# Start-up order of the first layer's row tiles on the tensor and scalar engines

A Trainium2 kernel in raw Bass, reviewed for correctness before it was run.

## The reference

~~~python
import numpy as np
import jax
import jax.numpy as jnp
def _softmax(x, axis=-1):
    return jax.nn.softmax(x, axis=axis)
def _gelu(x):
    return jax.nn.gelu(x, approximate=True)
def _silu(x):
    return jax.nn.silu(x)
def _sigmoid(x):
    return jax.nn.sigmoid(x)
def _layernorm(x, axis=-1, eps=1e-05):
    m = jnp.mean(x, axis=axis, keepdims=True)
    v = jnp.var(x, axis=axis, keepdims=True)
    return (x - m) / jnp.sqrt(v + eps)
def _scatter_add(tgt, idx, src, axis=0):
    return tgt.at[idx].add(src)
def _segment_sum(src, seg, n):
    return jax.ops.segment_sum(src, seg, n)
kernel_name = 'mk_adj_resnorm_d2_adj_r2_54deed'
def setup_inputs(seed: int=0):
    np.random.seed(seed)
    _w = jnp.asarray
    def _rec_inputs():
        import jax
        import jax.numpy as jnp
        _gk = jax.random.key(seed)
        x = 4.136e-05 + 0.9999 * jax.random.normal(jax.random.fold_in(_gk, 1), (4096, 256), jnp.float32)
        _a = jax.random.bernoulli(jax.random.fold_in(_gk, 2), 0.000976562, (4096, 4096))
        _a = jnp.logical_or(_a, jnp.swapaxes(_a, -1, -2))
        _a = jnp.logical_or(_a, jnp.eye(4096, dtype=bool))
        _af = _a.astype(jnp.float32)
        adj = _af
        return (x, adj)
    x, adj = _rec_inputs()
    def _L0_gnn_setup():
        import jax, jax.numpy as jnp
        import numpy as np
        N = 8192
        D_IN = 256
        D_OUT = 256
        AVG_DEG = 32.0
        key = jax.random.key(seed)
        k1, k2, k3, k4 = jax.random.split(key, 4)
        p = AVG_DEG / N
        adjacency = (jax.random.uniform(k1, (N, N)) < p).astype(jnp.float32)
        adjacency = jnp.maximum(adjacency, adjacency.T)
        node_degree = jnp.sum(adjacency, axis=1, keepdims=True) + 1.0
        x = jax.random.normal(k2, (N, D_IN), dtype=jnp.float32)
        W = jax.random.normal(k3, (D_IN, D_OUT), dtype=jnp.float32) * (1.0 / np.sqrt(D_IN))
        b = jax.random.normal(k4, (D_OUT,), dtype=jnp.float32) * 0.01
        return {'x': x, 'adjacency': adjacency, 'node_degree': node_degree, 'W': W, 'b': b}
    _L0_gnn_all = _L0_gnn_setup()
    _L0_gnn_in = {k: v for k, v in _L0_gnn_all.items() if k in ('W', 'b')}
    del _L0_gnn_all
    def _L1_gnn_setup():
        import jax, jax.numpy as jnp
        import numpy as np
        N = 3072
        D_IN = 256
        D_OUT = 256
        DENSITY = 0.005
        key = jax.random.key(seed)
        ks = jax.random.split(key, 12)
        x = jax.random.normal(ks[0], (N, D_IN), dtype=jnp.float32)
        adj_a = (jax.random.uniform(ks[1], (N, N)) < DENSITY).astype(jnp.float32)
        adj_b = (jax.random.uniform(ks[2], (N, N)) < DENSITY).astype(jnp.float32)
        W_sa = jax.random.normal(ks[3], (D_IN, D_OUT), dtype=jnp.float32) * (1.414 / np.sqrt(D_IN + D_OUT))
        a_sa = jax.random.normal(ks[4], (1, 2 * D_OUT), dtype=jnp.float32) * (1.414 / np.sqrt(1 + 2 * D_OUT))
        stdv = 1.0 / np.sqrt(D_OUT)
        W_gcnb = jax.random.uniform(ks[5], (D_IN, D_OUT), minval=-stdv, maxval=stdv, dtype=jnp.float32)
        b_gcnb = jax.random.uniform(ks[6], (D_OUT,), minval=-stdv, maxval=stdv, dtype=jnp.float32)
        s = 1.0 / np.sqrt(2 * D_IN)
        Wa = jax.random.uniform(ks[7], (1, 2 * D_IN), minval=-s, maxval=s, dtype=jnp.float32)
        ba = jax.random.uniform(ks[8], (1,), minval=-s, maxval=s, dtype=jnp.float32)
        Wb = jax.random.uniform(ks[9], (1, 2 * D_IN), minval=-s, maxval=s, dtype=jnp.float32)
        bb = jax.random.uniform(ks[10], (1,), minval=-s, maxval=s, dtype=jnp.float32)
        return {'x': x, 'adj_a': adj_a, 'adj_b': adj_b, 'W_sa': W_sa, 'a_sa': a_sa, 'W_gcnb': W_gcnb, 'b_gcnb': b_gcnb, 'Wa': Wa, 'ba': ba, 'Wb': Wb, 'bb': bb}
    _L1_gnn_all = _L1_gnn_setup()
    _L1_gnn_in = {k: v for k, v in _L1_gnn_all.items() if k in ('W_sa', 'a_sa', 'W_gcnb', 'b_gcnb', 'Wa', 'ba', 'Wb', 'bb')}
    del _L1_gnn_all
    return {'x': x, 'adj': adj, 'L0_gnn_W': _L0_gnn_in['W'], 'L0_gnn_b': _L0_gnn_in['b'], 'L1_gnn_W_sa': _L1_gnn_in['W_sa'], 'L1_gnn_a_sa': _L1_gnn_in['a_sa'], 'L1_gnn_W_gcnb': _L1_gnn_in['W_gcnb'], 'L1_gnn_b_gcnb': _L1_gnn_in['b_gcnb'], 'L1_gnn_Wa': _L1_gnn_in['Wa'], 'L1_gnn_ba': _L1_gnn_in['ba'], 'L1_gnn_Wb': _L1_gnn_in['Wb'], 'L1_gnn_bb': _L1_gnn_in['bb']}
def reference(x, adj, L0_gnn_W, L0_gnn_b, L1_gnn_W_sa, L1_gnn_a_sa, L1_gnn_W_gcnb, L1_gnn_b_gcnb, L1_gnn_Wa, L1_gnn_ba, L1_gnn_Wb, L1_gnn_bb):
    import jax
    import jax.numpy as jnp
    def _L0_gnn_ref(x, adjacency, node_degree, W, b):
        import jax, jax.numpy as jnp
        import numpy as np
        N = 8192
        D_IN = 256
        D_OUT = 256
        AVG_DEG = 32.0
        n = adjacency.shape[0]
        a_hat = adjacency + jnp.eye(n, dtype=adjacency.dtype)
        dinv = jax.lax.rsqrt(node_degree)
        a_norm = dinv * a_hat * dinv
        pooled = a_norm @ x + x
        return jax.nn.relu(pooled @ W + b)
    def _L1_gnn_ref(x, adj_a, adj_b, W_sa, a_sa, W_gcnb, b_gcnb, Wa, ba, Wb, bb):
        import jax, jax.numpy as jnp
        import numpy as np
        N = 3072
        D_IN = 256
        D_OUT = 256
        DENSITY = 0.005
        type_sum_a = adj_a @ x
        type_sum_b = adj_b @ x
        attn_a = jax.nn.sigmoid(jnp.concatenate([type_sum_a, x], axis=1) @ Wa.T + ba)
        attn_b = jax.nn.sigmoid(jnp.concatenate([type_sum_b, x], axis=1) @ Wb.T + bb)
        h = x @ W_sa
        Hd = h.shape[1]
        s_left = h @ a_sa[0, :Hd]
        s_right = h @ a_sa[0, Hd:]
        scores = s_left[:, None] + s_right[None, :]
        e = jnp.where(adj_a != 0, jnp.exp(-jax.nn.leaky_relu(scores, 0.01)), 0.0)
        attn = e / (jnp.sum(e, axis=1, keepdims=True) + 1e-05)
        x_a = attn @ h
        x_b = adj_b @ (x @ W_gcnb) + b_gcnb
        return jax.nn.sigmoid(attn_a * x_a + attn_b * x_b)
    deg = jnp.maximum((adj != 0).astype(jnp.float32).sum(-1), 1.0)
    x = _layernorm(x + _L0_gnn_ref(x, adj, deg[..., None], L0_gnn_W, L0_gnn_b), axis=-1)
    x = _layernorm(x + _L1_gnn_ref(x, adj, adj, L1_gnn_W_sa, L1_gnn_a_sa, L1_gnn_W_gcnb, L1_gnn_b_gcnb, L1_gnn_Wa, L1_gnn_ba, L1_gnn_Wb, L1_gnn_bb), axis=-1)
    return x
_drawn_inputs = setup_inputs
def setup_inputs(seed=0):
    import zlib
    import numpy as np
    out = dict(_drawn_inputs(seed))
    spreads = {}
    factors = {'L0_gnn_b': 8.0, 'L1_gnn_a_sa': 2.972, 'L1_gnn_b_gcnb': 8.0}
    for name, (base, spread) in spreads.items():
        noise = np.random.default_rng([zlib.crc32(name.encode()), seed]).standard_normal(out[name].shape)
        drawn = base * np.exp(spread * noise) if base else spread * noise
        out[name] = jnp.asarray(drawn.astype(out[name].dtype))
    for name, factor in factors.items():
        out[name] = (out[name] * factor).astype(out[name].dtype)
    return out
~~~

## The kernel before

This version passed the check below.

Parts that the change does not touch are left out, as marked.

~~~python
from contextlib import ExitStack
import concourse.bass as bass
from concourse import mybir
ALU = mybir.AluOpType
ACT = mybir.ActivationFunctionType
F32 = mybir.dt.float32
F32R = mybir.dt.float32r
U8 = mybir.dt.uint8
P = 128
CHUNK = 512
TPB = CHUNK // P
PACK = 4
EPS_NORM = 1e-5
EPS_SUM = 1e-5
SLOPE = 0.01
ZERO = 48.0
SLOTS = 6
XS_SLOTS = 2
EM_SLOTS = 4
EH_SLOTS = 4
AF_SLOTS = 4
AHEAD = 4
LOGITS, GATES, GATED, TANH, RESIDUAL, NORMED = 5, 6, 7, 8, 9, 11
UNROLL = 8
EPI = [2, 8, 14, 20]
# ... lines 26 to 28 left out
GATED_LINKS = 4
def two_layer_graph_kernel(nc, x, adj, W0, b0, Wsa, asa, Wg, bg, Wa, ba, Wb, bb, out):
    N, D = x.shape
    NT = N // P
    NB = N // CHUNK
    NG = NT // PACK
    KC = D // P
    QUARTER = N // 4
    SPILL = NB - SLOTS
    UNITS = 4
    JU = NT // UNITS
    x1_dram = nc.dram_tensor("x1_parts", [N, 2 * D], F32, kind="Internal").ap()
    sl_dram = nc.dram_tensor("s_left", [N, 1], F32, kind="Internal").ap()
    sr_dram = nc.dram_tensor("s_right", [N, 1], F32, kind="Internal").ap()
    spill_dram = nc.dram_tensor("adj_spill", [SPILL, P, NG * CHUNK], F32, kind="Internal").ap()
    with ExitStack() as ctx:
# ... lines 45 to 57 left out
        def sem(name):
            return ctx.enter_context(nc.semaphore(name))
# ... lines 60 to 80 left out
        VB = keep("VB", [P, 4, D], F32)
# ... lines 82 to 118 left out
        DG = D + 2
# ... lines 120 to 126 left out
        bgB = keep("bgB", [P, D], F32)
        late = a_adjw + 3 * NG * CHUNK * mybir.dt.size(F32)
        Wsa_0, _, at = sb("Wsa_0", [P, KC, D], F32, at=late)
        aB, _, at = sb("aB", [P, 2, D], F32, at=at)
        diag, _, at = sb("diag", [P, 4, P], F32, at=at)
        ones, _, _ = sb("ones", [P, P], F32, at=at)
        bank = [ctx.enter_context(nc.psum_tensor(f"bank{i}", [P, CHUNK], F32)) for i in range(8)]
# ... lines 134 to 138 left out
        DEN = D + 4
# ... lines 140 to 207 left out
        def tile_of(m):
            first = SLOTS * TPB
            if isinstance(m, int) and m < NT - first:
                return first + m
            return m - (NT - first)
        def slot_of(s):
            if isinstance(s, int) and s < SPILL:
                return SLOTS - SPILL + s
            return s - SPILL
# ... lines 217 to 220 left out
        EARLY = ((0, NG - SPILL - 2), (NG - SPILL, NG))
        LATE = (NG - SPILL - 2, NG - SPILL)
        LATE_STEP = (NG - 2) * PACK - 8
        def there(m):
            return not isinstance(m, int) or 0 <= m < NT
        def flat(ap):
# ... lines 227 to 229 left out
        def _(sp):
# ... lines 231 to 272 left out
            def stream(m, t):
                if there(m):
                    raw_in(m)
                if there(m - 6):
                    tile_out(m - 6, t % 2)
                if there(m - 2):
                    tile_in(m - 2, (t - 2) % 4)
                for k in range(SPILL):
                    if isinstance(m, int) and m == TPB * (k + 1) + 2:
                        spill(k)
            for m in range(2, (SPILL + 2) * TPB):
# ... lines 284 to 338 left out
            def block_streams(p, k):
                g0 = p * NG + NG
                for T in range(NG):
                    xs_in(g0 + T, T)
                    if T == 2 and k is not None:
                        back(k)
                    for t in range(TPB):
                        if T == (0 if t < 2 else (EPI[t - 2] + RESIDUAL) // PACK + 1):
                            xe_in(p * TPB + t, t % 2)
                        if T == min((EPI[t] + NORMED) // PACK + 1, NG - 1):
                            res_out(p * TPB + t, t % 2)
            for p in range(SPILL):
                block_streams(p, p)
            with sp.Fori(SPILL, NB - 1) as p:
                block_streams(p, None)
            last = (NB - 1) * TPB
            for t in range(TPB):
                xe_in(last + t, t % 2)
            for t in range(TPB):
                res_out(last + t, t % 2)
            for i in range(2):
                sp.wait_ge(s_out[i], 16 * NT // 2)
        @block.gpsimd
        def _(pool):
            pool.memset(ident[:, :], 0.0).then_inc(s_const, 1)
            pool.memset(ones[:, :], 1.0).then_inc(s_const, 1)
            for c, v in enumerate((-0.5, -1.0, EPS_NORM, 1.0)):
                pool.memset(consts[:, c:c + 1], v).then_inc(s_const, 1)
            pool.wait_ge(s_const, 6)
            pool.affine_select(out=ident[:, :], in_=ident[:, :], compare_op=ALU.not_equal, fill=1.0,
                               base=0, pattern=[[-1, P]], channel_multiplier=1).then_inc(s_const, 1)
            def degrees(m, t):
                i, d = t % 2, degs[:, t % 2, :]
                def link(ins, k):
                    ins.then_inc(s_rdeg, 1)
                    pool.wait_ge(s_rdeg, 5 * m + k)
                pool.wait_ge(s_conv, 4 * m + 4)
                after(pool, s_pl, 2 * (m - 3))
                link(pool.tensor_tensor(d[:, 0:2], degq[:, i, 0:2], degq[:, i, 2:4], ALU.add), 1)
                link(pool.tensor_tensor(d[:, 2:3], d[:, 0:1], d[:, 1:2], ALU.add), 2)
                past(pool)
                link(pool.tensor_scalar(d[:, 3:4], d[:, 2:3], -ZERO * N, 1.0, ALU.add, ALU.max), 3)
                link(pool.tensor_tensor(rdeg[:, t, 0:1], d[:, 3:4], consts[:, 1:2], ALU.pow), 4)
                pool.tensor_tensor(rdeg[:, t, 1:2], rdeg[:, t, 0:1], consts[:, 3:4], ALU.add).then_inc(s_rdeg, 1)
            def norm_scale(i, seen, value, done, count):
                pool.wait_ge(seen, value)
                pool.tensor_tensor(vare[:, i:i + 1], mv[:, i, 1:2], consts[:, 2:3], ALU.add).then_inc(done, 1)
                pool.wait_ge(done, 2 * count + 1)
                pool.tensor_tensor(rstd[:, i:i + 1], vare[:, i:i + 1], consts[:, 0:1], ALU.pow).then_inc(done, 1)
            def tile(m, t):
                if there(m):
                    degrees(m, t)
                if there(m - 3):
                    norm_scale((t - 3) % 2, s_c0, TILE0 * (m - 3) + AGGR0, s_rstd0, m - 3)
            for m in range(TPB):
                tile(m, m)
            with pool.Fori(1, NB) as s:
                for t in range(TPB):
                    tile(s * TPB + t, t)
            tile(NT, 0)
            def sum_step(n, k):
                if k == 0:
                    return
                pool.wait_ge(s_em, n + 1)
                if k > 1:
                    pool.wait_ge(s_rs, n)
                if k == 1:
                    after(pool, s_rs, n - 1)
                    pool.tensor_tensor(acc_first[:, :], em[:, 0, :], em[:, 1, :], ALU.add).then_inc(s_rs, 2)
                elif k < UNROLL:
                    pool.tensor_tensor(acc_first[:, :], acc_first[:, :], em[:, k % EM_SLOTS, :], ALU.add)\
                        .then_inc(s_rs, 1)
                elif k == UNROLL:
                    pool.tensor_tensor(acc[:, :], acc_first[:, :], em[:, 0, :], ALU.add).then_inc(s_rs, 1)
                else:
                    pool.tensor_tensor(acc[:, :], acc[:, :], em[:, k % EM_SLOTS, :], ALU.add).then_inc(s_rs, 1)
            pool.wait_ge(s_mm, UNITS * NT)
            for k in range(NT):
                sum_step(k, k)
                if k in (3, 6):
                    tile(NT + k // 3, k // 3)
            with pool.Fori(0, NB - 1) as p:
                for k in range(NT):
                    if k == UNROLL:
                        pool.wait_ge(s_denp, p + 1)
                    sum_step(p * NT + NT + k, k)
                    for t in range(TPB):
                        if k == EPI[t] + RESIDUAL:
                            norm_scale(t % 2, s_mv, p * TPB + t + 1, s_rstd1, p * TPB + t)
            for t in range(TPB):
                nt = (NB - 1) * TPB + t
                norm_scale(t % 2, s_mv, nt + 1, s_rstd1, nt)
        @block.scalar
        def _(act):
            def to_bytes(m, t, q):
                act.wait_ge(s_raw[q], 16 * m + 16)
                if q == 0:
                    after(act, s_turn, 2 * m - 2)
                    after(act, s_rdeg, 5 * m - 5)
                past(act)
                act.activation(rowb[:, t % 2, q * QUARTER:(q + 1) * QUARTER], raw[:, q, :], ACT.Copy,
                               bias=ZERO, accum_out=degq[:, t % 2, q:q + 1]).then_inc(s_conv, 1)
            def copy_words(m, slot, t, h):
                act.wait_ge(s_turn, 2 * m + h + 1)
                act.copy(adjw[:, bass.ds(slot, 1), h * NG // 2:(h + 1) * NG // 2, t * P:(t + 1) * P]
                         .rearrange("p a g i -> p (a g) i"),
                         turned[h][:, :].rearrange("p (g i) -> p g i", i=P)).then_inc(s_word, 1)
            def own_x(m, t):
                act.wait_ge(s_in[t], 4 * (m - t) + 16)
                act.wait_ge(s_rdeg, 5 * m + 5)
                after(act, s_tp, m)
                past(act)
                act.activation(pl[:, :], xres[:, t, :], ACT.Copy, scale=rdeg[:, t, 1:2]).then_inc(s_xr, 1)
            def pooled_high(m):
                act.wait_ge(s_tp, m + 1)
                after(act, s_y, m)
                act.copy(pT_hi[:, :], pT_ps[:, 0:D]).then_inc(s_pth, 1)
            def tile(m, t, prev):
                late = not isinstance(m, int) or m > 3
                if there(m):
                    to_bytes(m, t, 0)
                    to_bytes(m, t, 1)
                if there(m - 1) and late:
                    copy_words(m - 1, prev, (t - 1) % TPB, 0)
                if there(m):
                    to_bytes(m, t, 2)
                if there(m - 3):
                    pooled_high(m - 3)
                if there(m):
                    to_bytes(m, t, 3)
                if there(m - 2):
                    own_x(m - 2, (t - 2) % TPB)
                if there(m - 1) and late:
                    copy_words(m - 1, prev, (t - 1) % TPB, 1)
            tile(0, 0, None)
            for h in range(2):
                copy_words(0, slot_of(0), 0, h)
            for T in range(NG):
                act.wait_ge(s_xin[T], 16)
                act.copy(X[:, T * PACK:(T + 1) * PACK, 0:D], X_in[:, T * PACK:(T + 1) * PACK, D:2 * D])\
                    .then_inc(s_hi, 1)
            act.wait_ge(s_w, 16)
            act.copy(W0s[:, :, 0:D], W0_in[:, :, D:2 * D]).then_inc(s_hi, 1)
            for s in range(SPILL + 1):
                if s == SPILL:
                    act.wait_ge(s_prep, 9)
                for t in range(1 if s == 0 else 0, TPB):
                    tile(s * TPB + t, t, slot_of(s - 1 if t == 0 else s))
                    if s == 0 and t in (1, 2):
                        for h in range(2):
                            copy_words(t, slot_of(0), t, h)
            act.wait_ge(s_spill, 16 * SPILL)
            with act.Fori(SPILL + 1, NB) as s:
                for t in range(TPB):
                    tile(s * TPB + t, t, slot_of(s - 1 if t == 0 else s))
            tile(NT, 0, SLOTS - 1)
            tile(NT + 1, 1, None)
            def tables(first, last):
                act.activation(qsr[:, columns(first, last)], srj[:, columns(first, last)], ACT.Exp, scale=-SLOPE)\
                    .then_inc(s_tabe, 1)
            def step(n, sl, slot, k):
                T, b = group_of(k // PACK), k % PACK
                after(act, s_afu, n - AF_SLOTS + 1)
                chunk = adjw[:, bass.ds(slot, 1), T:T + 1, :].bitcast(U8)\
                    .rearrange("p a g (i b) -> p (a g i) b", b=PACK)[:, :, b]
                act.activation(af[:, k % AF_SLOTS, :], chunk, ACT.Copy, bias=-ZERO).then_inc(s_af, 1)
                act.activation(e1x[:, k % 2, :], sl, ACT.Exp, bias=nsr[:, T * PACK + b:T * PACK + b + 1],
                               scale=SLOPE - 1.0).then_inc(s_e1, 1)
                if not isinstance(n, int) or n > 0:
                    high(n, k)
            def high(n, k):
                act.wait_ge(s_em, n)
                after(act, s_step, n - EH_SLOTS)
                act.copy(ehi[:, (k - 1) % EH_SLOTS, :], em[:, (k - 1) % EM_SLOTS, :]).then_inc(s_ehi, 1)
            act.wait_ge(s_srj, 16 * len(EARLY))
            for first, last in EARLY:
                tables(first, last)
            act.wait_ge(s_tab, len(EARLY))
            act.wait_ge(s_slB[0], 16)
            act.wait_ge(s_mm, UNITS * (NT - 1) + 2)
            for k in range(NT):
                step(k, slB0[:, :], 0, k)
                if k == 2:
                    tile(NT + 2, 2, None)
                if k == LATE_STEP:
                    act.wait_ge(s_srj, 16 * (len(EARLY) + 1))
                    tables(*LATE)
                    act.wait_ge(s_dots, NT)
                    act.activation(esl[:, :], dots[:, :, 0], ACT.Exp, scale=SLOPE).then_inc(s_tabe, 1)
                    act.wait_ge(s_tab, len(EARLY) + 3)
            act.wait_ge(s_slB[1], 16)
            act.wait_ge(s_w3, 16 * 5)
            for whole, hi in ((Wsa_sb, Wsa_hi), (Wg_sb, Wg_hi)):
                act.copy(hi[:, :, :], whole[:, :, :]).then_inc(s_oh, 1)
            def high_parts(count):
                after(act, s_q, count * TPB)
                act.wait_ge(s_afu, (count + 1) * NT)
                for c in range(KC):
                    act.copy(otA_hi[:, c, :], accA[c][:, :]).then_inc(s_oh, 1)
                act.wait_ge(s_step, (count + 1) * NT)
                for c in range(KC):
                    act.copy(otE_hi[:, c, :], accE[c][:, :]).then_inc(s_oh, 1)
            def gates(nt, i):
                act.wait_ge(s_lg, nt + 1)
                act.activation(eg[:, i, :], lg[:, i, :], ACT.Exp, scale=-1.0).then_inc(s_eg, 1)
            def tanh(nt, i):
                act.wait_ge(s_w1, nt + 1)
                act.activation(w[:, i, :], w[:, i, :], ACT.Tanh, scale=0.5).then_inc(s_th, 1)
            def block_steps(p, slot):
                n0 = p * NT + NT
                for k in range(NT):
                    if k == AHEAD - 1:
                        high_parts(p)
                    step(n0 + k, flat(slB[:, bass.ds(p, 1), :]), slot, k)
                    for t in range(TPB):
                        if k == EPI[t] + GATES:
                            gates(p * TPB + t, t % 2)
                        if k == EPI[t] + TANH:
                            tanh(p * TPB + t, t % 2)
            block_steps(0, 1)
            with act.Fori(1, SLOTS - 1) as p:
                block_steps(p, p + 1)
            act.wait_ge(s_back, 16 * SPILL)
            with act.Fori(SLOTS - 1, NB - 1) as p:
                block_steps(p, p - (SLOTS - 1))
            high(NB * NT, 0)
            high_parts(NB - 1)
            for pair in range(0, TPB, 2):
                for t in (pair, pair + 1):
                    gates((NB - 1) * TPB + t, t % 2)
                for t in (pair, pair + 1):
                    tanh((NB - 1) * TPB + t, t % 2)
        @block.vector
        def _(dve):
            def low_part(parts, whole, g):
                dve.wait_ge(s_hi, g + 1)
                dve.tensor_tensor(parts[:, :, D:2 * D], whole[:, :, D:2 * D], parts[:, :, 0:D].bitcast(F32),
                                  ALU.subtract).then_inc(s_lo, 1)
            def vectors():
                dve.wait_ge(s_w2, 16 * 8)
                for a in range(2):
                    for c in range(KC):
                        after(dve, s_prep, 2 * a + c - 1)
                        dve.scalar_tensor_tensor(out=junk[:, c, :], in0=Wsa_0[:, c, :], scalar=1.0,
                                                 in1=aB[:, a, :], op0=ALU.mult, op1=ALU.mult,
                                                 accum_out=lg[:, a, c:c + 1]).then_inc(s_prep, 1)
                dve.wait_ge(s_prep, 4)
                dve.wait_ge(s_const, 7)
                for a in range(2):
                    for c in range(KC):
                        dve.tensor_scalar(diag[:, 2 * a + c, :], ident[:, :], lg[:, a, c:c + 1], None, ALU.mult)\
                            .then_inc(s_prep, 1)
            def to_float(m, slot, t, unit):
                dve.wait_ge(s_word, 2 * m + unit // 2 + 1)
                after(dve, s_mm, UNITS * (m - 1) + unit + 1)
                g = JU // PACK
                dve.tensor_scalar(
                    af0[:, unit, :].rearrange("p (g b i) -> p g b i", g=g, b=PACK),
                    adjw[:, bass.ds(slot, 1), unit * g:(unit + 1) * g, t * P:(t + 1) * P].bitcast(U8)
                    .rearrange("p a g (i b) -> p (a g) b i", b=PACK),
                    -ZERO, None, ALU.add).then_inc(s_af0, 1)
            def pooled(m, t):
                p, sums = pl[:, :], bank[t % 2]
                dve.wait_ge(s_mm, UNITS * m + UNITS)
                dve.wait_ge(s_xr, m + 1)
                dve.scalar_tensor_tensor(out=p, in0=sums[:, D:2 * D], scalar=rdeg[:, t, 0:1], in1=p,
                                         op0=ALU.mult, op1=ALU.add).then_inc(s_pl, 1)
                dve.wait_ge(s_pl, 2 * m + 1)
                dve.scalar_tensor_tensor(out=p, in0=sums[:, 0:D], scalar=rdeg[:, t, 0:1], in1=p,
                                         op0=ALU.mult, op1=ALU.add).then_inc(s_pl, 1)
            def pooled_low(m):
                dve.wait_ge(s_pth, m + 1)
# ... lines 611 to 640 left out
            def normed(m, t):
# ... lines 642 to 653 left out
                dot(m, t, 1)
            def tile(m, slot, t):
                a, e = (t - 2) % TPB, (t - 3) % TPB
                if there(m - 2):
                    pooled(m - 2, a)
                if there(m - 3):
                    relu(m - 3, e)
                if there(m):
                    to_float(m, slot, t, 0)
                if there(m - 3):
                    moments(m - 3, e)
                if there(m - 2):
                    pooled_low(m - 2)
                if there(m):
                    to_float(m, slot, t, 1)
                if there(m - 3):
                    normed(m - 3, e)
                if there(m):
                    to_float(m, slot, t, 2)
                if there(m - 3):
                    dot(m - 3, e, 2)
                    dot(m - 3, e, 3)
                if there(m):
                    to_float(m, slot, t, 3)
            tile(0, slot_of(0), 0)
            for T in range(NG):
                tiles = slice(T * PACK, (T + 1) * PACK)
                low_part(X[:, tiles, :], X_in[:, tiles, :], T)
            low_part(W0s[:, :, :], W0_in[:, :, :], NG)
            tile(1, slot_of(0), 1)
            vectors()
            tile(2, slot_of(0), 2)
            dve.wait_ge(s_prep_pe, 1)
            dve.tensor_copy(VB[:, 0:2, :], prep_ps[:, :].rearrange("p (a n) -> p a n", a=2)).then_inc(s_prep, 1)
            dve.wait_ge(s_prep, 9)
            for m in range(3, (SPILL + 1) * TPB):
                tile(m, slot_of(m // TPB), m % TPB)
            with dve.Fori(SPILL + 1, NB) as s:
                for t in range(TPB):
                    tile(s * TPB + t, slot_of(s), t)
            def tables(first, last):
                dve.tensor_scalar(nsr[:, columns(first, last)], srj[:, columns(first, last)], -1.0, None,
# ... lines 696 to 793 left out
                    dot(NT - 2, a, 2)
                    dot(NT - 2, a, 3)
                if k == 7:
                    relu(NT - 1, b)
                    moments(NT - 1, b)
                if k == 8:
                    normed(NT - 1, b)
                if k == 9:
                    dot(NT - 1, b, 2)
                    dot(NT - 1, b, 3)
                if k == LATE_STEP:
                    dve.wait_ge(s_srj, 16 * (len(EARLY) + 1))
                    tables(*LATE)
                    for a in range(2):
                        dve.wait_ge(s_dots, NT)
                        dve.tensor_scalar(gatex[:, :, a], dots[:, :, 2 + a], gbias[:, a:a + 1], None, ALU.add)\
                            .then_inc(s_tab, 1)
                    dve.wait_ge(s_tabe, len(EARLY) + 2)
                    dve.tensor_scalar(epsrow[:, :], esl[:, :], EPS_SUM, None, ALU.mult).then_inc(s_tab, 1)
            dve.wait_ge(s_tab, len(EARLY) + 4)
            dve.wait_ge(s_w3, 16 * 5)
            for k, (whole, hi, lo) in enumerate(((Wsa_sb, Wsa_hi, Wsa_lo), (Wg_sb, Wg_hi, Wg_lo))):
                dve.wait_ge(s_oh, k + 1)
                dve.tensor_tensor(lo[:, :, :], whole[:, :, :], hi[:, :, :].bitcast(F32), ALU.subtract)\
                    .then_inc(s_ol, 1)
            def block_steps(p):
                n0 = p * NT + NT
                for k in range(NT):
                    if k == AHEAD - 1:
                        low_parts(p)
                    step(n0 + k, k)
                    if k == AHEAD + 1:
                        sums(p)
                    for t in range(TPB):
                        nt = p * TPB + t
                        if k == EPI[t] + NORMED:
                            normalise(p, nt, t)
                        if k == EPI[t] + LOGITS:
                            logits(nt, t % 2)
                        if k == EPI[t] + GATED:
                            gated_sum(p, nt, t, nt * TILE1)
                        if k == EPI[t] + RESIDUAL:
                            residual(p, nt, t, nt * TILE1 + GATED_LINKS)
            block_steps(0)
            with dve.Fori(1, NB - 1) as p:
                block_steps(p)
            low(NB * NT, 0)
            sums(NB - 1)
            low_parts(NB - 1)
            last = (NB - 1) * TPB
            c = TILE1 * last
            for pair in range(0, TPB, 2):
                for t in (pair, pair + 1):
                    logits(last + t, t % 2)
                for t in (pair, pair + 1):
                    gated_sum(NB - 1, last + t, t, c)
                    c += GATED_LINKS
                for t in (pair, pair + 1):
                    residual(NB - 1, last + t, t, c)
                    c += TILE1 - GATED_LINKS
                for t in (pair, pair + 1):
                    normalise(NB - 1, last + t, t)
        @block.tensor
        def _(pe):
            pe.wait_ge(s_const, 7)
            def turn(m, i, h):
                words = rowb[:, i, :].bitcast(F32)
                pe.wait_ge(s_conv, 4 * m + 2 * h + 2)
                after(pe, s_word, 2 * m + h - 1)
                for g in range(NG // 2):
                    col = (h * NG // 2 + g) * P
                    ins = pe.transpose(turned[h][:, g * P:(g + 1) * P], words[:, col:col + P], ident[:, :])
                ins.then_inc(s_turn, 1)
            def sum_unit(m, i, unit):
                pe.wait_ge(s_af0, UNITS * m + unit + 1)
                if unit == 0:
                    after(pe, s_pl, 2 * (m - 1))
                if isinstance(m, int) and m == 0:
                    pe.wait_ge(s_lo, (unit + 1) * JU // PACK)
                for j in range(JU):
                    ins = pe.matmul(bank[i][:, :], af0[:, unit, j * P:(j + 1) * P], X[:, unit * JU + j, :],
                                    start=(unit == 0 and j == 0), stop=(unit == UNITS - 1 and j == JU - 1))
                ins.then_inc(s_mm, 1)
            def turn_pooled(m, i):
                pe.wait_ge(s_pl, 2 * m + 2)
                after(pe, s_ptl, m)
                for c in range(KC):
                    ins = pe.transpose(pT_ps[:, c * P:(c + 1) * P], pl[:, c * P:(c + 1) * P], ident[:, :])
                ins.then_inc(s_tp, 1)
            def product(m, i):
                pe.wait_ge(s_ptl, m + 1)
                after(pe, s_c0, TILE0 * (m - 2) + 2)
                for c in range(KC):
                    pe.matmul(y_ps[i][:, :], pT_hi[:, c * P:(c + 1) * P], W0s[:, c, :],
                              start=(c == 0), stop=False, skip_group_check=True)
                for c in range(KC):
                    ins = pe.matmul(y_ps[i][:, 0:D], pT_lo[:, c * P:(c + 1) * P], W0s[:, c, 0:D],
                                    start=False, stop=(c == KC - 1), skip_group_check=True)
                ins.then_inc(s_y, 1)
            def tile(m, i):
                for h in range(2):
                    if there(m):
                        turn(m, i, h)
                    for unit in (2 * h, 2 * h + 1):
                        if there(m - 1):
                            sum_unit(m - 1, (i - 1) % 2, unit)
                        if unit == 0 and there(m - 2):
                            turn_pooled(m - 2, i)
                if there(m - 2):
                    product(m - 2, i)
            tile(0, 0)
            for unit in range(UNITS):
                sum_unit(0, 0, unit)
            for h in range(2):
                turn(1, 1, h)
            for unit in range(UNITS):
                sum_unit(1, 1, unit)
            for h in range(2):
                turn(2, 0, h)
            turn_pooled(0, 0)
            pe.wait_ge(s_lo, NG + 1)
            product(0, 0)
            pe.wait_ge(s_prep, 8)
            for v in range(4):
                ins = pe.matmul(prep_ps[:, v * P:(v + 1) * P], ones[:, :], diag[:, v, :], start=True, stop=True)
            ins.then_inc(s_prep_pe, 1)
            tile(3, 1)
            with pe.Fori(2, NT // 2) as pair:
                for i in range(2):
                    tile(2 * pair + i, i)
            tile(NT, NT % 2)
            def step(n, k, landed, start, stop, p):
                i = k // PACK % XS_SLOTS
                tile = xs[:, i, k % PACK, :]
                hi = [tile[:, c * P:(c + 1) * P] for c in range(KC)]
                lo = [tile[:, D + c * P:D + (c + 1) * P] for c in range(KC)]
                if k % PACK == 0:
                    pe.wait_ge(s_xs[i], landed)
                pe.wait_ge(s_af, n + 1)
                a, eh, el = af[:, k % AF_SLOTS, :], ehi[:, k % EH_SLOTS, :], elo[:, k % EH_SLOTS, :]
                for c in range(KC):
                    if start and p is not None:
                        pe.wait_ge(s_ol, 2 * KC * p + 3 + c)
                    pe.matmul(accA[c][:, :], hi[c], a, start=start, stop=False, skip_group_check=True)
                    ins = pe.matmul(accA[c][:, :], lo[c], a, start=False, stop=stop, skip_group_check=True)
                ins.then_inc(s_afu, 1)
                pe.wait_ge(s_ehi, n + 1)
                for c in range(KC):
                    if start and p is not None:
                        pe.wait_ge(s_ol, 2 * KC * p + 3 + KC + c)
                    if start and p is None and c == 1:
                        pe.wait_ge(s_pl, 2 * NT)
                    pe.matmul(accE[c][:, :], hi[c], eh, start=start, stop=False, skip_group_check=True)
                    pe.matmul(accE[c][:, :], lo[c], eh, start=False, stop=False, skip_group_check=True)
                pe.wait_ge(s_elo, n + 1)
                for c in range(KC):
                    ins = pe.matmul(accE[c][:, :], hi[c], el, start=False, stop=stop, skip_group_check=True)
                ins.then_inc(s_step, 1)
            def row_sums(count):
                pe.wait_ge(s_rs, (count + 1) * NT)
                after(pe, s_qr, count * TPB)
                for t in range(TPB):
                    ins = pe.matmul(den_ps[:, DEN + t:DEN + t + 1], acc[:, t * P:(t + 1) * P], consts[:, 3:4],
                                    start=True, stop=True, skip_group_check=True)
                ins.then_inc(s_denp, 1)
            def weights(p, nt, t):
                i = t % 2
                if t == 0:
                    pe.wait_ge(s_ol, 2 * KC * p + 2 + 2 * KC)
                if t == 1:
                    pe.wait_ge(s_den, p + 1)
                after(pe, s_qr, nt - 1)
                for q, n, a_hi, a_lo, w_hi, w_lo in ((qE, D, otE_hi, otE_lo, Wsa_hi, Wsa_lo),
                                                     (qA, DG, otA_hi, otA_lo, Wg_hi, Wg_lo)):
                    for c in range(KC):
                        for a, b in ((a_hi, w_hi), (a_hi, w_lo), (a_lo, w_hi)):
                            ins = pe.matmul(q[i][:, 0:n], a[:, c, t * P:(t + 1) * P], b[:, c, :],
                                            start=(c == 0 and b is w_hi and a is a_hi),
                                            stop=(c == KC - 1 and a is a_lo), skip_group_check=True)
                ins.then_inc(s_q, 1)
            per = 16 * NG // XS_SLOTS
            pe.wait_ge(s_word, 2 * NT)
            pe.wait_ge(s_pl, 2 * (NT - 1))
            for k in range(NT):
                if k == NT - 1:
                    row_sums(0)
                step(k, k, 16 * (k // UNROLL) + 16, k == 0, k == NT - 1, None)
                if k == 0:
                    turn_pooled(NT - 1, (NT - 1) % 2)
                if k == 1:
                    product(NT - 1, (NT - 1) % 2)
            pe.wait_ge(s_w3, 16 * 5)
            def block_steps(p):
                n0, c0 = p * NT + NT, p * per + per
                for k in range(NT):
                    if k == NT - 1:
                        row_sums(p + 1)
                    step(n0 + k, k, c0 + 16 * (k // UNROLL) + 16, k == 0, k == NT - 1, p)
                    for t in range(TPB):
                        if k == EPI[t]:
                            weights(p, p * TPB + t, t)
            block_steps(0)
            with pe.Fori(1, NB - 1) as p:
                block_steps(p)
            for t in range(TPB):
                weights(NB - 1, (NB - 1) * TPB + t, t)
_INS = ['x', 'adj', 'L0_gnn_W', 'L0_gnn_b', 'L1_gnn_W_sa', 'L1_gnn_a_sa', 'L1_gnn_W_gcnb', 'L1_gnn_b_gcnb',
        'L1_gnn_Wa', 'L1_gnn_ba', 'L1_gnn_Wb', 'L1_gnn_bb']
_OUTS = [((4096, 256), 'float32')]
def kernel(**inputs):
    import numpy as _np
    import concourse.bacc as _bacc
    from concourse import mybir as _mybir
    from concourse.bass_utils import run_bass_kernel_spmd as _run
    nc = _bacc.Bacc("TRN2", target_bir_lowering=False, num_devices=1, dynamic_dma_scratch_size=1024)
    arrays, args = {}, []
    for name in _INS:
        a = _np.ascontiguousarray(inputs[name])
        arrays[f"in_{name}_dram"] = a
        args.append(nc.dram_tensor(f"in_{name}_dram", a.shape, _mybir.dt.from_np(a.dtype), kind="ExternalInput").ap())
    for i, (shape, dtype) in enumerate(_OUTS):
        dt = _mybir.dt.from_np(_np.dtype(dtype))
        args.append(nc.dram_tensor(f"out_{i}_dram", shape, dt, kind="ExternalOutput").ap())
    two_layer_graph_kernel(nc, *args)
    r = _run(nc, [arrays], core_ids=[0])
    got = tuple(r.results[0][f"out_{i}_dram"] for i in range(len(_OUTS)))
    return got[0]
~~~

## The change

The first few row tiles of layer one are issued by hand before the steady loop begins. The change fills the wait for tile 0's pooled rows: TensorE transposes the first half of tile 3 and runs half of tile 2's neighbour sums before tile 0's weight product and the small attention-vector product. ScalarE takes the high part of tile 0's pooled rows as soon as tile 2's words are copied, so VectorE can carry on converting tile 2 earlier. The rest of tile 3's step follows in an order that fits the same dependencies, and the steady loop is unchanged.

~~~diff
--- before.py
+++ after.py
@@ -461,9 +461,9 @@
                 if there(m - 1) and late:
                     copy_words(m - 1, prev, (t - 1) % TPB, 0)
                 if there(m):
                     to_bytes(m, t, 2)
-                if there(m - 3):
+                if there(m - 3) and late:
                     pooled_high(m - 3)
                 if there(m):
                     to_bytes(m, t, 3)
                 if there(m - 2):
@@ -486,8 +486,10 @@
                     tile(s * TPB + t, t, slot_of(s - 1 if t == 0 else s))
                     if s == 0 and t in (1, 2):
                         for h in range(2):
                             copy_words(t, slot_of(0), t, h)
+                        if t == 2:
+                            pooled_high(0)
             act.wait_ge(s_spill, 16 * SPILL)
             with act.Fori(SPILL + 1, NB) as s:
                 for t in range(TPB):
                     tile(s * TPB + t, t, slot_of(s - 1 if t == 0 else s))
@@ -910,15 +912,22 @@
                 sum_unit(1, 1, unit)
             for h in range(2):
                 turn(2, 0, h)
             turn_pooled(0, 0)
+            turn(3, 1, 0)
+            sum_unit(2, 0, 0)
+            sum_unit(2, 0, 1)
             pe.wait_ge(s_lo, NG + 1)
             product(0, 0)
             pe.wait_ge(s_prep, 8)
             for v in range(4):
                 ins = pe.matmul(prep_ps[:, v * P:(v + 1) * P], ones[:, :], diag[:, v, :], start=True, stop=True)
             ins.then_inc(s_prep_pe, 1)
-            tile(3, 1)
+            turn_pooled(1, 1)
+            turn(3, 1, 1)
+            sum_unit(2, 0, 2)
+            sum_unit(2, 0, 3)
+            product(1, 1)
             with pe.Fori(2, NT // 2) as pair:
                 for i in range(2):
                     tile(2 * pair + i, i)
             tile(NT, NT % 2)
~~~

## The check

The check is the build for the chip, then a run in the instruction-level simulator with its race detector on. The run must end, and the outputs must be finite and agree with the reference within bounds. The ways it can end:

A. it passes
B. a data race: two accesses to the same memory (SBUF, PSUM or DRAM) that nothing orders, a PSUM bank conflict among them
C. a semaphore race: a wait that different increments can meet, or an increment or clear that is not ordered with a wait and can change what the wait sees
D. deadlock or hang: instructions wait on each other for ever, whether the build finds the cycle, the simulator stops, or the run times out
E. NaN or inf turns up in an output or on the way
F. wrong values: finite, but they differ from the reference by more than the check allows
G. a read of memory that was never written or still holds another tile's data, or an access out of bounds
H. the build refuses the kernel: no space, an operand or instruction that the hardware rules do not allow, or a check of the builder such as low-precision accumulation
I. the chip stops the program with an error

## The review, before the run

Constants: NT=32, NB=8, NG=8, UNITS=4, SPILL=2.

**Work issued exactly once.** The unrolled `tile(3, 1)` on PE held `turn(3,1,0)`, `turn(3,1,1)`, `sum_unit(2,0,0..3)`, `turn_pooled(1,1)` and `product(1,1)`. All appear once in the new list, with the same bank indices. Within each of `s_turn`, `s_mm`, `s_tp` and `s_y` the order of increments is unchanged, so every counted wait keeps its meaning.

On ACT, `there(m - 3) and late` drops only m=3, because `late` is true for m>3 and for loop variables. `pooled_high(0)` is issued once, after tile 2's words. Tiles 32 to 34 still issue `pooled_high(29..31)`.

**Deadlock, the main risk.**
- ACT now blocks in `pooled_high(0)` on `s_tp` ≥ 1 before any `to_bytes(3, q)`. That needs `turn_pooled(0,0)`, hence `s_pl` ≥ 2 from DVE `pooled(0)`. `pooled(0)` needs `s_mm` ≥ 4 and `s_xr` ≥ 1, and `own_x(0)` is earlier on ACT.
- PE reaches `turn_pooled(0,0)` after `turn(2,0,1)`, which needs `s_conv` ≥ 12 and `s_word` ≥ 4. Both come from ACT work ahead of `pooled_high(0)`.
- DVE runs `vectors()` before `pooled(0)`, so the `s_w2` loads must not sit behind tile 3's conversion. Those SP lines are hidden. A load placed behind the whole of row 4's input would need `to_bytes(3,3)`, which already followed `pooled_high(0)` in the old order, so that layout would have hung before.
- PE `turn(3,1,0)` needs `s_conv` ≥ 14 and `s_word` ≥ 5. ACT supplies both once `pooled_high(0)` passes, and `turn_pooled(0,0)` is ahead of it on PE.
- `sum_unit(2,0,0)` and `(2,0,1)` need `s_af0` ≥ 9 and 10. DVE's `to_float(2,1)` follows `pooled_low(0)`, which needs `s_pth` ≥ 1 and no later PE work.
- DVE then finishes `to_float(2,3)` and stops on `s_prep_pe`. PE's `product(0,0)` needs `s_ptl` ≥ 1 and the next wait needs `s_prep` ≥ 8; both precede that stop.
- `turn_pooled(1,1)` needs `s_pl` ≥ 4, from DVE tile 3 after the `VB` copy. It is correctly placed after the `prep_ps` matmuls; ahead of them it would have closed a cycle.
- ACT tile 4 needs `s_turn` ≥ 7 before `pooled_high(1)`, and `turn(3,1,0)` is done by then. `copy_words(3,…,1)` needs `s_turn` ≥ 8. `turn(3,1,1)` waits only for `s_conv` ≥ 16 and `s_word` ≥ 6, both from earlier ACT work.
- `product(1,1)` needs `s_ptl` ≥ 2 through `pooled_high(1)`, which nothing later on PE holds up.

**Buffer reuse.**
- `bank[0]`: `sum_unit(2,0,0)` waits for `s_pl` ≥ 2, so `pooled(0)` has finished reading.
- `turned[0]`: `s_word` ≥ 5 means `copy_words(2,…,0)` is done. `turned[1]`: `s_word` ≥ 6.
- `rowb[:, 1]`: `to_bytes(3,0)` waits for `s_turn` ≥ 4.
- `af0`: each `to_float` unit waits for its own `s_mm`.
- `pT_ps`: `turn_pooled(1,1)` waits for `s_ptl` ≥ 1, after both readers. `pT_hi` is guarded by `s_y`, and `pl` by `s_tp`.
- `adjw`: `copy_words(3,…,0)` can now precede the prep product. It writes slot 4, while `Wsa_0`, `aB`, `diag` and `ones` use 6.5 KB from the start of slot 3.

**PSUM sharing.** The hidden bank map is the least visible place. The old version orders a `prep_ps` alias with `pT_ps`, `y_ps[1]` or `turned[1]`. All three stay safe. `turn(3,1,1)` still follows `turn_pooled(1,1)`, hence the `VB` copy. `copy_words(2,…,1)` still precedes `pooled_high(0)`, hence `product(0,0)`. An alias with `bank[0]` or `turned[0]` would already have raced. Tile 2's open accumulation group in `bank[0]` is untouched by other starts, since `first_mm` clears only its own bank, as the Trainium skill's PSUM page says.

**Numerics.** No operand or accumulation order within a group changes.

Least trust: the PE segment from `turn(3, 1, 0)` to `turn_pooled(1, 1)`, together with the hidden SP load order.

A 0.90, B 0.03, C 0.01, D 0.04, E 0.002, F 0.01, G 0.003, H 0.004, I 0.001

Forecast: A

## The result

The version passed the check.

## An earlier try

An earlier version of this change deadlocked:

~~~text
DeadlockException: Deadlock detected!
simulate(): machine quiescent with 8 timeline(s) still parked — deadlock:
  core 0 I-1179: parked on SemWait { wait: SyncWait { sync_type: semaphore, id: 134, ant_name: Some("s_c0"), wait_mode: sem_ge_imm, wait_value: Some(5), wait_reg: None }, receive_overhead_ns: 35 }
  core 0 I-1181: parked on DeviceAcquire { device: Engine { engine: Pool, component: WAIT_STAGE }, role: OTHER, parts: DeviceParts { mask: 65535, mode: 0 } }
  core 0 I-1183: parked on DeviceAcquire { device: Engine { engine: Pool, component: WAIT_STAGE }, role: OTHER, parts: DeviceParts { mask: 65535, mode: 0 } }
  core 0 I-1796: parked on SemWait { wait: SyncWait { sync_type: semaphore, id: 130, ant_name: Some("s_tp"), wait_mode: sem_ge_imm, wait_value: Some(2), wait_reg: None }, receive_overhead_ns: 4 }
  core 0 I-208: parked on SemWait { wait: SyncWait { sync_type: semaphore, id: 121, ant_name: Some("s_conv"), wait_mode: sem_ge_imm, wait_value: Some(20), wait_reg: None }, receive_overhead_ns: 0 }
[cut]
~~~

From that version to this one:

~~~diff
--- before.py
+++ after.py
@@ -912,26 +912,26 @@
                 sum_unit(1, 1, unit)
             for h in range(2):
                 turn(2, 0, h)
             turn_pooled(0, 0)
             turn(3, 1, 0)
             sum_unit(2, 0, 0)
             sum_unit(2, 0, 1)
             pe.wait_ge(s_lo, NG + 1)
             product(0, 0)
+            pe.wait_ge(s_prep, 8)
+            for v in range(4):
+                ins = pe.matmul(prep_ps[:, v * P:(v + 1) * P], ones[:, :], diag[:, v, :], start=True, stop=True)
+            ins.then_inc(s_prep_pe, 1)
             turn_pooled(1, 1)
             turn(3, 1, 1)
             sum_unit(2, 0, 2)
             sum_unit(2, 0, 3)
-            pe.wait_ge(s_prep, 8)
-            for v in range(4):
-                ins = pe.matmul(prep_ps[:, v * P:(v + 1) * P], ones[:, :], diag[:, v, :], start=True, stop=True)
-            ins.then_inc(s_prep_pe, 1)
             product(1, 1)
             with pe.Fori(2, NT // 2) as pair:
                 for i in range(2):
                     tile(2 * pair + i, i)
             tile(NT, NT % 2)
             def step(n, k, landed, start, stop, p):
                 i = k // PACK % XS_SLOTS
                 tile = xs[:, i, k % PACK, :]
                 hi = [tile[:, c * P:(c + 1) * P] for c in range(KC)]
~~~

## Which parts matter

Each of these was run through the same check:

- the change without its part at lines 465 to 465 (from `if there(m - 3):`) of the kernel before: failed with a data race ("PsumBankConflict: PSUM bank conflict (core 0): Activation READ(bank4) and the earlier DVE READ(bank4) both use PSUM bank 4, partitions 0-31, and nothing orders them: the earlier instruction is DVE instruction #29 and engine Activation is only synchronized with DVE instructions through #27. Two engines may not access one 2048-byte PSUM bank within the same 32-partition quadrant at the same time, reads included and whether or not their bytes overlap (here partitions 0-127 on DVE and 0-127 on Activation): the bank is one single-ported RAM per partition and ")
- the change without its part at lines 490 to 490 (from `act.wait_ge(s_spill, 16 * SPILL)`) of the kernel before: deadlocked ("DeadlockException: Deadlock detected! / simulate(): machine quiescent with 24 timeline(s) still parked — deadlock: /   core 0 I-1179: parked on SemWait { wait: SyncWait { sync_type: semaphore, id: 134, ant_name: Some("s_c0"), wait_mode: sem_ge_imm, wait_value: Some(5), wait_reg: None }, receive_overhead_ns: 35 }")

## Why

The change only reorders start-up work that already existed. Besides the guards on buffer reuse, the order of increments within each semaphore and the accumulation order within a group, two things must stay true. Each piece must be issued exactly once. Each wait's producer must not depend, through any engine, on work issued behind that wait.

**Order on the tensor engine.** The order is now `product(0, 0)`, the `prep_ps` matmuls with `ins.then_inc(s_prep_pe, 1)`, then `turn_pooled(1, 1)`.
- `turn_pooled(1, 1)` opens with `pe.wait_ge(s_pl, 2 * m + 2)`, which is `s_pl` ≥ 4. Counts 3 and 4 come from `pooled(1)` on the vector engine.
- `pooled(1)` is in VectorE's tile 3, and that tile follows `dve.wait_ge(s_prep_pe, 1)` in code order. The prep matmuls must therefore come first on PE, and they do.
- Their own wait, `pe.wait_ge(s_prep, 8)`, is met by `vectors()`, which VectorE runs before tile 2.

The earlier try is the small slip. It issued `turn_pooled(1, 1)` before the prep matmuls. PE waited for `s_pl` ≥ 4, whose producer sat behind VectorE's wait on `s_prep_pe`. That semaphore's only printed increment sat behind PE's wait. The report is cut before any line that shows this pair. Its parked wait on `s_tp` ≥ 2 fits `pooled_high(1)`, which needs that second transpose. The diff between the two versions moves only the prep block, so that move removed the deadlock.

**Work placed in front of `product(0, 0)`.** PE now runs `turn(3, 1, 0)` and two units of tile 2's sums first.
- The second unit needs `s_af0` ≥ 10, from VectorE's `to_float(2, …, 1)`. That follows `pooled_low(0)`, which waits on `dve.wait_ge(s_pth, m + 1)`.
- ScalarE supplies that through `pooled_high(0)`, which needs `s_tp` ≥ 1. `turn_pooled(0, 0)` gives it, and it is already ahead on PE.
- No link in this chain needs `product(0, 0)`, so this chain closes no cycle.

**Exactly one `pooled_high(0)`.** The guard `if there(m - 3) and late:` drops the call at m = 3, and `if t == 2: pooled_high(0)` replaces it. Both halves were tested.
- Guard left out: tile 0's high part is copied twice, and the run failed with a PSUM bank conflict. The message names an Activation read and an unordered VectorE read of bank 4. That fits the second copy of `pT_ps` meeting VectorE's read in `pooled_low(0)`, since the repeated call waits only for `s_tp` ≥ 1. The bank map and the body of `pooled_low` after its first wait are left out, so that identification is inference.
- New call left out: nobody copies tile 0's high part, and the run deadlocked. By code order VectorE stops in `pooled_low(0)` at `s_pth` ≥ 1, and PE stops at `sum_unit(2, 0, 1)` for `s_af0` ≥ 10. The next increment of `s_pth` in ScalarE's program order is in `pooled_high(1)`. It needs `turn_pooled(1, 1)`, which is further down PE's list. The printed report shows only the wait on `s_c0`.

**Buffer reuse.** `sum_unit(2, 0, 0)` overwrites `bank[0]` behind `after(pe, s_pl, 2 * (m - 1))`, that is, after `pooled(0)` has read it. `turn(3, 1, h)` overwrites `turned[h]` behind `after(pe, s_word, 2 * m + h - 1)`. The code's `after` helper is left out, but it is unchanged and the check, with its race detector on, passed.

**Not settled.** Whether the reorder saves time is not shown. Whether leaving `pooled_high(0)` in its old place with the new PE order would also pass was not run.

## On a chip

The simulator pass does not show the intended gain on silicon, since no timing is shown and the tensor engine page says the PE clock depends on how densely it is fed. Correctness rests in part on semaphores attached to the producing instructions, which by the PSUM page fire on completion, and on every printed accumulation group opening with `start=True`. No chip run is shown.

## The review in hindsight

The forecast was right. The deciding step was placing `turn_pooled(1,1)` against the prep matmuls: "It is correctly placed after the `prep_ps` matmuls; ahead of them it would have closed a cycle." The earlier try had that order and deadlocked.

The count of `pooled_high` calls ("`pooled_high(0)` is issued once, after tile 2's words") was another step that mattered. Leaving out either half of that pair gave a data race in one case and a deadlock in the other.

The review also named the PE segment from `turn(3, 1, 0)` to `turn_pooled(1, 1)` as least trusted, and that span contains the spot where the earlier try failed. Its reasoning on the `s_w2` loads and the PSUM bank map rested on lines left out, which it said. The runs show no real flaw in it.

## What to carry to other kernels

When hand-ordered start-up code is reshuffled on one in-order engine, take each moved wait, find its producer, and list every wait ahead of that producer on its own engine. If one of those needs something now issued later on the first engine, the machine stops, as the earlier try did.

When a call moves from a general routine to a special place, check the guard that removes the old call together with the line that adds the new one. Here the version with the doubled call failed with a PSUM bank conflict even though both accesses named in the message were reads, and the version with the missing call deadlocked.
